# A change to a kernel

A Trainium2 kernel in raw Bass. Each change is traced through the code before it is run; then its result is given, and at the end why.

## The inputs

From the reference program:

~~~python
kernel_name = 'mk_adaln_d1_jaxref_r8_8e65b1'
~~~

The reference program's inputs, by name, type and shape:

~~~text
L0_attn_x: float32 [4, 1024, 128]
L0_attn_Wq: float32 [128, 128]
L0_attn_Wk: float32 [128, 128]
L0_attn_Wv: float32 [128, 128]
L0_attn_Wf: float32 [16, 128]
L0_attn_Wg1: float32 [8, 128]
L0_attn_Wg2: float32 [128, 8]
L0_attn_ln_w: float32 [128]
L0_attn_Wo: float32 [128, 128]
L0_ffn_router_w: float32 [8, 128]
L0_ffn_expert_bias: float32 [8]
L0_ffn_w1: float32 [8, 256, 128]
L0_ffn_w3: float32 [8, 256, 128]
L0_ffn_w2: float32 [8, 128, 256]
L0_ffn_sw1: float32 [2, 256, 128]
L0_ffn_sw3: float32 [2, 256, 128]
L0_ffn_sw2: float32 [2, 128, 256]
L0_c: float32 [4, 128]
L0_wmod: float32 [128, 768]
~~~

## The kernel

This version passes the check below. Parts that the changes do not touch are left out, as marked.

~~~python
from contextlib import ExitStack
import concourse.bass as bass
from concourse import mybir
ALU = mybir.AluOpType
ACT = mybir.ActivationFunctionType
AX = mybir.AxisListType
F32 = mybir.dt.float32
F32R = mybir.dt.float32r
I32 = mybir.dt.int32
U32 = mybir.dt.uint32
P = 128
TB = 512
NT = TB // P
# ... lines 14 to 20 left out
        self.eng, self.sem, self.before, self.n = eng, sem, before, 0
# ... lines 22 to 25 left out
def rsqrt(dve, link, y, x, t, s):
    link(dve.tensor_scalar(t.bitcast(I32), x.bitcast(I32), 1, None, ALU.logical_shift_right))
    link(dve.tensor_scalar(y.bitcast(I32), t.bitcast(I32), -1, RSQRT_SEED, ALU.mult, ALU.add))
    link(dve.tensor_tensor(t, x, y, ALU.mult))
    link(dve.scalar_tensor_tensor(t, t, -0.5, y, ALU.mult, ALU.mult))
    link(dve.scalar_tensor_tensor(y, t, 1.5, y, ALU.add, ALU.mult))
    root = 0.375 ** 0.5
    link(dve.scalar_tensor_tensor(t, x, root, y, ALU.mult, ALU.mult))
    link(dve.tensor_tensor(s, t, y, ALU.mult))
    link(dve.scalar_tensor_tensor(t, s, -1.25 / root, s, ALU.add, ALU.mult))
    link(dve.scalar_tensor_tensor(y, t, 1.875, y, ALU.add, ALU.mult))
# ... lines 37 to 42 left out
def build(nc, x, cmod, attw, wg12, w13T, w2T, bias, consts, ids, tiles, pads, H, out):
    B, N, D = x.shape
    HD = D // H
    NEXP = bias.shape[0]
# ... lines 47 to 49 left out
    NB = B * N // TB
# ... lines 51 to 58 left out
    NQ = 2 * H
# ... lines 60 to 67 left out
    with ExitStack() as ctx:
        def sb(name, shape, dt=F32):
            return ctx.enter_context(nc.sbuf_tensor(name, shape, dt))
        def sem(name):
            return ctx.enter_context(nc.semaphore(name))
        def parts(whole, *widths):
            ends = [sum(widths[:n + 1]) for n in range(len(widths))]
            return [whole[:, e - w:e] for e, w in zip(ends, widths)]
        consts_sb = sb("consts_sb", list(consts.shape))
        ident, head_ones, center, before, ones, mean_col, expert_no, keep, region = \
            parts(consts_sb, P, H, P, P, P, 1, NEXP, NB, NEXP)
        ids_sb = sb("ids_sb", [P, 2, NB * NT], I32)
        tiles_sb = sb("tiles_sb", [1, NTILE + NEXP])
        tile_no, one_row = tiles_sb[:, 0:NTILE], tiles_sb[:, NTILE:NTILE + NEXP]
        spread_v = sb("spread_v", [P, HD, P], F32R)
        gather_v = sb("gather_v", [P, 2, NQ])
        cmod_sb = sb("cmod_sb", [P, B + 6 * P])
        c_sb, wmod_sb = parts(cmod_sb, B, 6 * P)
        sc = sb("sc", [P, B])
        sc_wide = sb("sc_wide", [P, B, P])
        shift1 = sb("shift1", [P, NB])
        scale1 = sb("scale1", [P, NB])
        shift2 = sb("shift2", [P, NB])
        scale2 = sb("scale2", [P, NB])
        gain_b = sb("gain_b", [P, B, P])
        w2_gain = sb("w2_gain", [P, B, NF1, P])
        watt = sb("watt", [P, 5, P])
        watt_hi = sb("watt_hi", [P, 5, P], F32R)
        watt_lo = sb("watt_lo", [P, 5, P], F32R)
        attw_sb = sb("attw_sb", [P, 4 * P + H + 1 + NEXP])
        wqkv_sb, wf_sb, wo_sb, lnw_sb, rw_sb = parts(attw_sb, 3 * P, H, P, 1, NEXP)
        wg_sb = sb("wg_sb", [HD, 2 * P])
        wg1_sb, wg2_sb = parts(wg_sb, P, P)
        wo_ln = sb("wo_ln", [P, P])
        wo_c = sb("wo_c", [P, B, P])
        w13_hi = sb("w13_hi", [P, NFF, NC * 2 * P], F32R)
        w13_lo = sb("w13_lo", [P, NFF, NC * 2 * P], F32R)
        w2_sb = sb("w2_sb", [P, NFF, NC, P])
        bias_sb = sb("bias_sb", [P, NEXP])
        xall = sb("xall", [P, NB * NT, P])
        bn = sb("bn", [P, NB * NT, 6])
        mv = sb("mv", [P, NB * NT, 2])
        var1 = sb("var1", [P, NB * NT])
        rstd1 = sb("rstd1", [P, NB * NT])
        nmr1 = sb("nmr1", [P, NB * NT])
        tmp1 = sb("tmp1", [P, NB * NT])
        xn1 = sb("xn1", [P, NT, P])
        hT = sb("hT", [P, TB])
        hT_hi = sb("hT_hi", [P, TB], F32R)
        hT_lo = sb("hT_lo", [P, TB], F32R)
        decay, gate, qT, khat = (sb(n, [P, 2, TB]) for n in ("decay", "gate", "qT", "khat"))
        kT = sb("kT", [P, TB])
        vT = sb("vT", [P, TB])
        vT_hi = sb("vT_hi", [P, TB], F32R)
# ... lines 122 to 129 stand in the diff
        S = sb("S", [P, HD, TB])
        qS = sb("qS", [P, HD - 1, TB])
        og = sb("og", [P, TB])
        oc_sq = sb("oc_sq", [P, TB])
        carrier = sb("carrier", [P, 6])
        base = sb("base", [P, NEXP])
        bn2 = sb("bn2", [P, NT, 6])
        mv2 = sb("mv2", [P, NT, 2])
        nmr2 = sb("nmr2", [P, NT])
        xn2 = sb("xn2", [P, NT, P])
        h2 = sb("h2", [P, 2, NT, ROW])
        h2T_hi = sb("h2T_hi", [P, TB], F32R)
        h2T_lo = sb("h2T_lo", [P, TB], F32R)
        hot = sb("hot", [P, 2, NT, NEXP])
        both = sb("both", [P, NT, NEXP])
        top = sb("top", [P, NT, 8])
        dif = sb("dif", [P, NT])
        wt = sb("wt", [P, 2, NB * NT])
        tanh_d = sb("tanh_d", [P, NT])
        chosen = sb("chosen", [P, 2, NT, NEXP])
        target_i = sb("target_i", [P, 2, 2, NT], I32)
        work = sb("work", [P, NFF * TB])
        w13 = work[:, 0:NSH * TB].rearrange("p (e n) -> p e n", n=TB)
        w13_in = work[:, (NFF - 2) * TB:].rearrange("p (e n) -> p e n", n=TB)
        G, silu, shared, h2T = parts(work, NF1 * TB, NC * TB, TB, TB)
        G = G.rearrange("p (c n) -> p c n", n=TB)
        silu = silu.rearrange("p (c n) -> p c n", n=TB)
        shared = shared.rearrange("p (t n) -> p t n", n=P)
        gain_a, gsign, gabs = (a[:, :].rearrange("p (b n) -> p b n", n=P) for a in
                               (og, oc_sq, xn2[:, :, :].rearrange("p t n -> p (t n)")))
        counts = sb("counts", [1, NEXP])
        ntiles_i = sb("ntiles_i", [1, NEXP], I32)
        ntiles = sb("ntiles", [1, NEXP])
        last = sb("last", [1, NEXP])
        jump = sb("jump", [1, NEXP])
        pad_row = sb("pad_row", [1, NEXP], I32)
        past, skip = (a[0:1, :, :].rearrange("p a n -> p (a n)")[:, 0:NTILE * NEXP].rearrange("p (j e) -> p j e", e=NEXP)
                      for a in (gate, qS[:, 0:2, :]))
        tile_sum = sb("tile_sum", [1, 2, NTILE])
        tile_row = sb("tile_row", [1, NTILE], I32)
        tile_expert = sb("tile_expert", [1, NTILE + BEHIND_D], I32)
        h2_spare = S[:, :, :].rearrange("p v n -> p (v n)")[:, 0:2 * NT * ROW].rearrange("p (k t w) -> p k t w", k=2, w=ROW)
        rows, y_sb, t_silu = (a.rearrange("p (u n) -> p u n", n=n) for a, n in zip(
            parts(S[:, :, :].rearrange("p v n -> p (v n)"), U * ROW, U * P, 2 * HID), (ROW, P, HID)))
        t_G = decay[:, :, :].rearrange("p a (r n) -> p (a r) n", n=HID)
        t_GT = qS[:, 0:2, :].rearrange("p a (r n) -> p (a r) n", n=HID)
        t_hi, t_lo = (a[:, :].rearrange("p (r n) -> p r n", n=P) for a in (vT_hi, vT_lo))
        y_in = [a[:, 0:NB, :].bitcast(F32) for a in (w13_hi, w13_lo)]
        total = S
        diag = [a.rearrange("p (k t n) -> p k t n", t=NT, n=P) for a in
                (*parts(work, *[2 * TB] * 5), *parts(w2_gain[:, :, :, :].rearrange("p b c n -> p (b c n)"), *[2 * TB] * 2),
                 qT[:, :, :].rearrange("p a n -> p (a n)"))]
        ff = [ctx.enter_context(nc.psum_tensor(f"ff{n}", [P, TB], F32)) for n in range(4)]
        ybank = ctx.enter_context(nc.psum_tensor("ybank", [P, TB], F32))
        at = [ctx.enter_context(nc.psum_tensor(f"at{n}", [P, TB], F32)) for n in range(2)]
# ... lines 185 to 191 stand in the diff
        s_sc = sem("s_sc")
        s_scw = sem("s_scw")
        s_gather = sem("s_gather")
        s_mod = sem("s_mod")
        s_rows = sem("s_rows")
        s_watt = sem("s_watt")
        s_watt_hi = sem("s_watt_hi")
        s_watt_lo = sem("s_watt_lo")
        s_gains = sem("s_gains")
        s_ready = sem("s_ready")
        s_w13_in = [sem(f"s_w13_in{n}") for n in range(2)]
        s_w13_hi = sem("s_w13_hi")
        s_w13_lo = sem("s_w13_lo")
        s_st1 = sem("s_st1")
        s_xn1 = sem("s_xn1")
        s_t1 = sem("s_t1")
        s_hT = sem("s_hT")
        s_hT_hi = sem("s_hT_hi")
        s_hT_lo = sem("s_hT_lo")
        s_proj = sem("s_proj")
        s_act = sem("s_act")
        s_ksq = sem("s_ksq")
        s_v_hi = sem("s_v_hi")
        s_v_lo = sem("s_v_lo")
        s_decay = sem("s_decay")
        s_n2 = sem("s_n2")
        s_n2c = sem("s_n2c")
        s_norm = sem("s_norm")
        s_rnw = sem("s_rnw")
        s_rnT = sem("s_rnT")
        s_khat = sem("s_khat")
        s_vb = sem("s_vb")
        s_qS = sem("s_qS")
        s_q7 = sem("s_q7")
        s_red = sem("s_red")
        s_og = sem("s_og")
        s_sq = sem("s_sq")
        s_musq = sem("s_musq")
        s_out = sem("s_out")
        s_var = sem("s_var")
        s_varc = sem("s_varc")
        s_var2 = sem("s_var2")
        s_rs = sem("s_rs")
        s_x2 = sem("s_x2")
# ... lines 236 to 295 left out
        def on(f, b, *a):
            if 0 <= b < NB:
                f(b, *a)
# ... lines 299 to 302 left out
        def squares(b):
            return (x_sq_end, t_sq_end, mu_end) if b == NB - 1 else (x_sq, t_sq, mu)
# ... lines 305 to 308 left out
        def pair_of(b, n):
            return (abank, bbank) if b > NB - 3 and n % 2 == 0 else (ff[0], ff[1])
        def down_bank(b):
            return obank if b == NB - 2 else ff[0]
# ... lines 313 to 315 left out
        def projected(b, n):
            return abank if b else (abank, bbank, at[1], obank, bbank)[n]
# ... lines 318 to 377 left out
        def _(pe):
# ... lines 379 to 384 left out
            for n, j in enumerate((0, 1, 3, 4)):
                ins = pe.matmul(ff[0][:, n * B:(n + 1) * B], wmod_sb[:, j * P:(j + 1) * P], sc[:, :], start=True, stop=True)
            ins.then_inc(s_mod, 1)
            pe.wait_ge(ld["attw"], LD["attw"])
            pe.matmul(bbank[:, 0:P], wg1_sb[:, :], wg2_sb[:, :], start=True, stop=True).then_inc(s_mod, 1)
            def by_row(bank, j):
                pe.wait_ge(s_scw, 1)
                pe.wait_ge(s_ready, 1)
                for b in range(B):
                    ins = pe.matmul(bank[:, b * P:(b + 1) * P], sc_wide[:, b, :], wmod_sb[:, j * P:(j + 1) * P],
# ... lines 395 to 412 left out
            def k_norms(b):
# ... lines 414 to 416 left out
                wait(pe, s_var2, b - 2)
                for t in range(NT):
                    ins = pe.matmul(x_sq[:, t * H:(t + 1) * H], ksq[:, t * P:(t + 1) * P], head_ones[:, :],
# ... lines 420 to 428 left out
            def spread(b, v):
                if v == 0:
                    wait(pe, s_v_hi, b + 1)
                    wait(pe, s_v_lo, b + 1)
                wait(pe, s_scan[half(v)], scans(b, v) - 1)
                pe.matmul(at[half(v)][:, :], spread_v[:, v, :], vT_hi[:, :], start=True, stop=False)
                pe.matmul(at[half(v)][:, :], spread_v[:, v, :], vT_lo[:, :], start=False, stop=True).then_inc(s_vb, 1)
# ... lines 436 to 450 left out
            def project_out(b, rows_out):
                bank = at[0] if b == NB - 1 else bbank
# ... lines 453 to 457 left out
                for t in range(NT):
                    ins = pe.matmul(bank[:, t * P:(t + 1) * P], og[:, t * P:(t + 1) * P], wo_c[:, b // BPB, :],
                                    start=True, stop=True)
                ins.then_inc(s_out, 1)
            def means(b, chains, routed):
                sq, _, mean = squares(b)
                wait(pe, s_og, b + 1)
                if b < NB - 1:
                    wait(pe, s_rs, RSQRT_STEPS * chains)
                    wait(pe, s_var2, b)
# ... lines 468 to 472 left out
                for t in range(NT):
                    ins = pe.matmul(sq[:, NT * H + t:NT * H + t + 1], oc_sq[:, t * P:(t + 1) * P], mean_col[:, :],
                                    start=True, stop=True)
                ins.then_inc(s_var, 1)
            def transpose_x2(b, residuals):
                bank = at[1] if b == NB - 1 else bbank
# ... lines 479 to 484 left out
                for t in range(NT):
                    ins = pe.transpose(bank[:, t * P:(t + 1) * P], xn2[:, t, :], ident[:, :])
                ins.then_inc(s_t2, 1)
            def logits(b):
                wait(pe, s_h2T, b + 1)
                wait(pe, s_rt, RT_STEPS * b)
                if b < NB - 1:
                    wait(pe, s_rs, RSQRT_STEPS * (b + 4))
                    wait(pe, s_var2, b + 1)
                else:
                    wait(pe, s_tgt, TGT_STEPS * b)
                for t in range(NT):
                    ins = pe.matmul(lg[:, t * NEXP:(t + 1) * NEXP], h2T[:, t * P:(t + 1) * P], rw_sb[:, :],
                                    start=True, stop=True)
                ins.then_inc(s_logit, 1)
            def transpose_back(b):
                bank = at[0] if b == NB - 1 else abank if b == NB - 2 else bbank
# ... lines 502 to 506 left out
                for t in range(NT):
                    ins = pe.transpose(bank[:, t * P:(t + 1) * P], h2T[:, t * P:(t + 1) * P], ident[:, :])
                ins.then_inc(s_hb, 1)
            def positions(b):
# ... lines 511 to 513 left out
                pe.matmul(pos[:, 0:NEXP], before[:, :], flat[:, 0:NEXP], start=True, stop=True)
                pe.matmul(pos[:, NEXP:], ones[:, :], flat[:, :], start=True, stop=False)
                pe.matmul(pos[:, NEXP:NT * NEXP], before[:, :], flat[:, NEXP:], start=False, stop=False)
                for t in range(2, NT + 1):
                    ins = pe.matmul(pos[:, t * NEXP:], ones[:, :], flat[:, 0:(NT + 1 - t) * NEXP],
                                    start=False, stop=(t == NT))
                ins.then_inc(s_pos, 1)
            def up(b, n):
# ... lines 522 to 529 left out
                if pair_of(b, n)[0] is ff[0]:
# ... lines 531 to 536 left out
                    ins = split3(pair_of(b, n)[j][:, :], w13_hi[:, e, w], w13_lo[:, e, w], h2T_hi[:, :], h2T_lo[:, :])
                ins.then_inc(s_f1, 1)
            def down(b):
                wait(pe, s_G, NF1 * (b + 1))
                if b == 0:
                    pe.wait_ge(s_w2g, B)
                for t in range(NT):
                    for n in range(NF1):
                        ins = pe.matmul(down_bank(b)[:, t * P:(t + 1) * P], hidden(b, n)[:, t * P:(t + 1) * P],
                                        w2_gain[:, b // BPB, n, :], start=(n == 0), stop=(n == NF1 - 1))
                ins.then_inc(s_f2, 1)
            pe.wait_ge(ld["consts"], LD["consts"])
            transpose_x1(0)
            pe.wait_ge(s_watt_hi, 1)
            pe.wait_ge(s_watt_lo, 1)
            project(0, 0)
            project(0, 1)
            k_norms(0)
            project(0, 2)
            project(0, 3)
            transpose_rn(0)
            def first_period():
                spread(0, 0)
                project(0, 4)
                spread(0, 1)
                transpose_x1(1)
                by_row(ff[1], 2)
                spread(0, 2)
                project(1, 0)
                spread(0, 3)
                by_row(ff[0], 5)
                project(1, 1)
                k_norms(1)
                spread(0, 4)
                project(1, 2)
                spread(0, 5)
                project(1, 3)
                spread(0, 6)
                project(1, 4)
                spread(0, 7)
                gather(0, 0)
                transpose_rn(1)
                pe.wait_ge(s_wog, 1)
                pe.wait_ge(s_act, 5)
                pe.matmul(bbank[:, :], center[:, :], xn2[:, :, :].rearrange("p t n -> p (t n)"), start=True, stop=True) \
# ... lines 582 to 588 stand in the diff
                on(spread, i, 2)
                on(project, i + 1, 1)
                on(gather, i - 1, 1)
                on(k_norms, i + 1)
                on(up, i - 3, 3)
                on(spread, i, 3)
                on(means, i - 1, i + 1, i - 2)
                on(project_out, i - 1, i - 2)
                on(spread, i, 4)
                on(project, i + 1, 2)
                on(down, i - 3)
                on(spread, i, 5)
                on(transpose_x2, i - 2, i)
                on(project, i + 1, 3)
                on(logits, i - 2)
                on(spread, i, 6)
                on(spread, i, 7)
                on(up, i - 2, 0)
# ... lines 607 to 612 stand in the diff
                on(gather, i, 0)
            def drain():
                a, b, c = NB - 3, NB - 2, NB - 1
                transpose_x2(b, b + 1)
                up(a, 2)
                gather(c, 1)
                logits(b)
                transpose_back(b)
                means(c, 0, 0)
                project_out(c, 0)
                positions(b)
                up(a, 3)
                down(a)
                up(b, 0)
                up(b, 1)
                transpose_x2(c, 0)
                up(b, 2)
                logits(c)
                transpose_back(c)
                up(b, 3)
                positions(c)
                up(c, 0)
                up(c, 1)
                down(b)
                up(c, 2)
                up(c, 3)
                down(c)
            first_period()
            for i in range(1, NB):
                period(i)
            drain()
            pe.wait_ge(s_shared, NB)
            pe.wait_ge(s_table, 1)
            pe.wait_ge(s_w13_lo, NFF)
            w_hi = w13_hi[:, NSH:, :].rearrange("p e n -> p (e n)")
            w_lo = w13_lo[:, NSH:, :].rearrange("p e n -> p (e n)")
            w_2 = w2_sb[:, NSH:, :, :].rearrange("p e c n -> p (e c n)")
            experts = []
            def rows_T(q, u):
                j = q * U + u
                wait(pe, s_trow[u], 16 * q + 16)
                wait(pe, s_thi, j - 1)
                wait(pe, s_tlo, j - 1)
                pe.transpose(at[u % 2][:, 0:P], rows[:, u, 0:P], ident[:, :]).then_inc(s_tr, 1)
            def first(q, u):
# ... lines 658 to 663 left out
                pe.matmul(ff[u % 2][:, :], t_lo[:, u % RING, :], w_hi[:, w], start=True, stop=False)
                pe.matmul(ff[u % 2][:, :], t_hi[:, u % RING, :], w_hi[:, w], start=False, stop=False)
                pe.matmul(ff[u % 2][:, :], t_hi[:, u % RING, :], w_lo[:, w], start=False, stop=True).then_inc(s_tf1, 1)
            def G_T(q, u):
# ... lines 668 to 670 left out
                for c in range(NC):
                    ins = pe.transpose(ff[2 + u % 2][:, c * P:(c + 1) * P], t_G[:, u % RING, c * P:(c + 1) * P], ident[:, :])
                ins.then_inc(s_tGt, 1)
            def second(q, u, turn):
                j = q * U + u
                e = experts[BEHIND_D + j - turn // LOAD * LOAD * U]
                bank = (ybank, obank)[u % 2]
                wait(pe, s_tGT, j + 1)
                wait(pe, s_ty, j - 1)
                for c in range(NC):
                    ins = pe.matmul(bank[:, 0:P], t_GT[:, u % RING, c * P:(c + 1) * P],
# ... lines 682 to 716 left out
        def _(act):
            act.wait_ge(ld["mod"], LD["mod"])
            act.activation(sc[:, :], c_sb[:, :], ACT.Silu).then_inc(s_sc, 1)
            def normalise_x1(b):
                wait(act, s_st1, min(b, 3) + 1)
                wait(act, s_t1, b)
                for t in range(NT):
                    col = b * NT + t
                    ins = act.activation(xn1[:, t, :], xall[:, col, :], ACT.Identity, bias=nmr1[:, col:col + 1],
                                         scale=rstd1[:, col:col + 1])
# ... lines 727 to 768 left out
            def square_mean(b):
                wait(act, s_var, b + 1)
                wait(act, s_varc, b)
                act.activation(mean_sq[:, :], squares(b)[2], ACT.Square).then_inc(s_musq, 1)
            def widen_norms(b):
                wait(act, s_rs, RSQRT_STEPS * (b + 1))
                wait(act, s_rnT, b)
                act.activation(rn_wide[:, :, :, :], rn.rearrange("p (t h) -> p t h", h=H).unsqueeze(3)
                               .broadcast_to([P, NT, H, HD]), ACT.Copy).then_inc(s_rnw, 1)
# ... lines 778 to 784 left out
            def modulate_2(b):
# ... lines 786 to 789 left out
                bank = at[1] if b == NB - 1 else bbank
                act.activation(h2T[:, :], bank[:, :], ACT.Identity, bias=shift2[:, b:b + 1], scale=scale2[:, b:b + 1]) \
# ... lines 792 to 796 left out
            def take_rows(b):
                bank = at[0] if b == NB - 1 else abank if b == NB - 2 else bbank
# ... lines 799 to 806 left out
                for k in range(2):
                    ins = act.activation(token_rows(b)[:, k, :, 0:P], bank[:, :].rearrange("p (t n) -> p t n", n=P), ACT.Copy)
# ... lines 809 to 839 left out
            def first_period():
# ... lines 841 to 852 left out
                act.activation(wo_c[:, :, :], bbank[:, :].rearrange("p (b n) -> p b n", n=P), ACT.Copy).then_inc(s_woc, 1)
# ... lines 854 to 933 left out
            def silu_rows(q, u):
# ... lines 935 to 937 left out
                act.activation(t_silu[:, u % 2, :], ff[u % 2][:, 0:HID], ACT.Silu).then_inc(s_tsilu, 1)
            def take_y(q, u):
# ... lines 940 to 942 left out
                act.activation(y_sb[:, u, :], (ybank, obank)[u % 2][:, 0:P], ACT.Copy).then_inc(s_ty, 1)
# ... lines 944 to 962 left out
        def _(pool):
# ... lines 964 to 975 left out
            def query(b, v):
# ... lines 977 to 980 left out
                pool.tensor_tensor(qS[:, v, :], S[:, v, :], qT[:, b % 2, :], ALU.mult).then_inc(s_qS, 1)
            def add_shared(b):
                wait(pool, s_shared, b + 1)
                x_b = xall[:, b * NT:(b + 1) * NT, :]
                pool.tensor_tensor(x_b, x_b, shared[:, :, :], ALU.add).then_inc(s_xsh, 1)
# ... lines 986 to 989 left out
            def scatter(b, first, last):
                if first == 0:
# ... lines 992 to 994 left out
                    pool.tensor_tensor(carrier[:, 2:3], keep[:, 0:1], keep[:, 0:1], ALU.mult).then_inc(s_car, 1)
# ... lines 996 to 1004 left out
            def weights(b):
                wait(pool, s_tanh, b + 1)
                for k, sign in enumerate((0.5, -0.5)):
                    ins = pool.tensor_scalar(wt[:, k, b * NT:(b + 1) * NT], tanh_d[:, :], sign, 0.5, ALU.mult, ALU.add)
# ... lines 1009 to 1014 left out
            def gain_w2():
# ... lines 1016 to 1018 left out
                for k in range(B):
                    pool.tensor_tensor(w2_gain[:, k, :, :], w2, gain_b[:, k, :].unsqueeze(1).broadcast_to([P, NF1, P]), ALU.mult) \
# ... lines 1021 to 1025 left out
            for k in range(2):
                ins = pool.tensor_copy(gather_v[:, k, k * H:(k + 1) * H], head_ones[:, :])
# ... lines 1028 to 1075 left out
                on(add_shared, i - 3)
                on(split_v, i + 1)
            def drain():
                a, b, c = NB - 3, NB - 2, NB - 1
                query(c, 5)
                query(c, 6)
                weights(a)
                number_rows(a)
                scatter(a, 0, 4)
                score_gap(b)
                scatter(a, 4, 8)
                weights(b)
                number_rows(b)
                scatter(b, 0, 1)
                split_h2(b)
                scatter(b, 1, 5)
                add_shared(a)
                scatter(b, 5, 8)
                split_h2(c)
                score_gap(c)
                weights(c)
                number_rows(c)
                scatter(c, 0, 8)
                add_shared(b)
                add_shared(c)
            first_period()
            for i in range(1, NB):
                period(i)
            drain()
            def body(q, start, end):
                for u in range(U):
                    j = q * U + u
                    wait(pool, s_tcar, j)
                    wait(pool, s_ty, j + 1)
                    wait(pool, s_trow[u], 16 * q + 16)
                    pool.tensor_tensor(carrier[:, 3:4], keep[:, 0:1], keep[:, 0:1], ALU.mult).then_inc(s_tcar, 1)
                    pool.indirect_dma_start(
                        out=y_dram[:, :], out_offset=bass.IndirectOffsetOnAxis(ap=rows[:, u, P:P + 1].bitcast(I32), axis=0),
                        in_=y_sb[:, u, :], in_offset=None).then_inc(s_yrow[u], 16)
            turns(pool, body)
        @block.vector
        def _(dve):
            link = Chain(dve, s_set, 0)
            def raw_statistics(a, b):
# ... lines 1120 to 1134 stand in the diff
            statistics_1(0, NT)
            dve.wait_ge(s_mod, 1)
            m = ff[0]
            for n, dst, one in ((0, shift1, 0.0), (1, scale1, 1.0), (2, shift2, 0.0), (3, scale2, 1.0)):
                ins = dve.tensor_scalar(dst[:, :].rearrange("p (b k) -> p b k", k=BPB),
                                        m[:, n * B:(n + 1) * B].unsqueeze(2).broadcast_to([P, B, BPB]), one, None, ALU.add)
            ins.then_inc(s_ready, 1)
            dve.wait_ge(ld["attw"], LD["attw"])
            dve.tensor_copy(watt[:, 0:3, :].rearrange("p w n -> p (w n)"), wqkv_sb)
            dve.tensor_copy(watt[:, 3, :].rearrange("p (h k) -> p h k", k=HD), wf_sb[:, :].unsqueeze(2).broadcast_to([P, H, HD]))
            dve.wait_ge(s_mod, 2)
            link(dve.tensor_copy(watt[:, 4, :], bbank[:, 0:P]))
            dve.nop().then_inc(s_watt, 1)
            dve.wait_ge(s_sc, 1)
            dve.tensor_copy(sc_wide[:, :, :], sc[:, :].unsqueeze(2).broadcast_to([P, B, P])).then_inc(s_scw, 1)
            dve.wait_ge(s_watt_hi, 1)
            dve.tensor_tensor(watt_lo[:, :, :], watt[:, :, :], watt_hi[:, :, :].bitcast(F32), ALU.subtract) \
                .then_inc(s_watt_lo, 1)
            dve.wait_ge(s_hT_hi, 1)
            dve.tensor_tensor(hT_lo[:, :], hT[:, :], hT_hi[:, :].bitcast(F32), ALU.subtract).then_inc(s_hT_lo, 1)
            dve.wait_ge(ld["x1"], LD["x1"])
            raw_statistics(NT, 2 * NT)
            statistics_1(NT, 2 * NT)
            dve.wait_ge(ld["consts"], LD["consts"])
            dve.tensor_copy(spread_v[:, :, :].rearrange("p v (h k) -> p v h k", k=HD),
                            ident[:, :].rearrange("p (h v) -> p v h", v=HD).unsqueeze(3).broadcast_to([P, HD, H, HD]))
            dve.tensor_copy(base[:, :], region[:, :])
            link(dve.memset(tile_expert[:, :], 0))
            def gains(n, bank, dst, sign, size):
                g = bank[:, :].rearrange("p (b n) -> p b n", n=P)
                dve.wait_ge(s_rows, n + 1)
                dve.tensor_scalar(sign, g, 0.0, 2.0, ALU.is_ge, ALU.mult)
                link(dve.tensor_scalar(size, g, -1.0, 0.25, ALU.mult, ALU.max))
                link(dve.tensor_tensor(size, size, g, ALU.max))
                link(dve.scalar_tensor_tensor(dst[:, :, :], sign, -1.0, size, ALU.add, ALU.mult))
                dve.nop().then_inc(s_gains, 1)
            def fold_gain_a():
                link(dve.tensor_scalar(wo_ln[:, :], wo_sb[:, :], lnw_sb[:, 0:1], None, ALU.mult))
                link(dve.tensor_tensor(xn2[:, :, :], gain_a[:, :, :], wo_ln[:, :].unsqueeze(1).broadcast_to([P, B, P]), ALU.mult))
                dve.nop().then_inc(s_wog, 1)
            table = [1, NTILE, NEXP]
            def pads_known(link):
                link(dve.tensor_copy(pad_row[:, :], base[0:1, :]))
                dve.nop().then_inc(s_prow, 1)
            def count_tiles(link):
                link(dve.tensor_tensor(counts[:, :], base[0:1, :], region[0:1, :], ALU.subtract))
                link(dve.tensor_scalar(ntiles_i[:, :], counts[:, :], float(P - 1), None, ALU.add))
                link(dve.tensor_scalar(ntiles_i[:, :], ntiles_i[:, :], P.bit_length() - 1, None, ALU.logical_shift_right))
                link(dve.tensor_copy(ntiles[:, :], ntiles_i[:, :]))
                link(dve.tensor_tensor_scan(last[:, :], one_row, ntiles[:, :], 0.0, ALU.mult, ALU.add))
                link(dve.tensor_scalar(jump[:, :], ntiles[:, :], float(-P), float(REG), ALU.mult, ALU.add))
            def tiles_past(link):
                link(dve.tensor_tensor(past[:, :, :], tile_no.unsqueeze(2).broadcast_to(table),
                                       last[:, :].unsqueeze(1).broadcast_to(table), ALU.is_ge))
                link(dve.tensor_tensor(skip[:, :, :], past[:, :, :], jump[:, :].unsqueeze(1).broadcast_to(table), ALU.mult))
            def table_of_tiles(link):
                link(dve.tensor_reduce(tile_sum[:, 0, :], past[:, :, :], AX.X, ALU.add))
                link(dve.tensor_reduce(tile_sum[:, 1, :], skip[:, :, :], AX.X, ALU.add))
                link(dve.tensor_scalar(tile_expert[:, BEHIND_D:], tile_sum[:, 0, :], float(NEXP - 1), None, ALU.min))
                link(dve.scalar_tensor_tensor(tile_row[:, :], tile_no, float(P), tile_sum[:, 1, :], ALU.mult, ALU.add))
# ... lines 1195 to 1197 left out
            lg_te = lg.rearrange("p (t e) -> p t e", e=NEXP)
            found_te = found.bitcast(U32).rearrange("p (t e) -> p t e", e=8)
            def update(b, v):
# ... lines 1201 to 1203 left out
                dve.tensor_tensor(at[half(v)][:, :], at[half(v)][:, :], khat[:, b % 2, :], ALU.mult).then_inc(s_upd[half(v)], 1)
            def scan(b, v):
# ... lines 1206 to 1214 left out
                dve.tensor_tensor_scan(S[:, v, :], decay[:, b % 2, :], at[half(v)][:, :], before_it, ALU.mult, ALU.add) \
                    .then_inc(s_scan[half(v)], 1)
            def last_query(b):
# ... lines 1218 to 1220 left out
                dve.tensor_tensor(khat[:, b % 2, :], S[:, HD - 1, :], qT[:, b % 2, :], ALU.mult).then_inc(s_q7, 1)
            def gate_o(b):
# ... lines 1223 to 1226 left out
                dve.scalar_tensor_tensor(og[:, :], gate[:, b % 2, :], 1.0, obank[:, :], ALU.add, ALU.mult).then_inc(s_og, 1)
            def clamp_norms(b):
                wait(dve, s_n2, b + 1)
                wait(dve, s_musq, b - 1)
                dve.tensor_scalar(x_sq[:, 0:NT * H], x_sq[:, 0:NT * H], 1e-24, None, ALU.max).then_inc(s_n2c, 1)
            def o_variance(b):
                wait(dve, s_var, b + 1)
                wait(dve, s_musq, b + 1)
                ovar = squares(b)[0][:, NT * H:NT * H + NT]
                dve.scalar_tensor_tensor(ovar, ovar, 4e-5, mean_sq[:, :], ALU.add, ALU.subtract).then_inc(s_varc, 1)
            def roots(n, a, z, norms, ovars, vars2):
                wait(dve, s_n2c, norms)
                wait(dve, s_varc, ovars)
                wait(dve, s_var2, vars2)
                wait(dve, s_xn2, vars2 - 1)
                if a == 0:
                    wait(dve, s_rnw, min(n, NB))
                sq, spare, _ = squares(ovars - 1)
                rsqrt(dve, Chain(dve, s_rs, RSQRT_STEPS * n), rsq[:, a:z], sq[:, a:z], spare[:, a:z], rtmp[:, a:z])
            def widen_norms(b):
                wait(dve, s_rnT, b)
                dve.tensor_copy(rn_wide[:, :, :, :], rn.rearrange("p (t h) -> p t h", h=H).unsqueeze(3)
                                .broadcast_to([P, NT, H, HD])).then_inc(s_rnw, 1)
            def normalise_k(b):
                wait(dve, s_rnT, b + 1)
                wait(dve, s_red, 2 * (b - 1))
                dve.tensor_tensor(khat[:, b % 2, :], abank[:, :], kT[:, :], ALU.mult).then_inc(s_khat, 1)
            def residual(b):
                wait(dve, s_out, b + 1)
                bank = at[0] if b == NB - 1 else bbank
                for t in range(NT):
                    o = bank[:, t * P:(t + 1) * P]
                    xt = xall[:, b * NT + t, :]
                    ins = dve.scalar_tensor_tensor(xt, o, orstd[:, t:t + 1], xt, ALU.mult, ALU.add)
                ins.then_inc(s_x2, 1)
            def statistics_2(b):
                dve.wait_ge(s_x2, b + 1)
                wait(dve, s_st2, b)
                dve.memset(carrier[:, 0:1], 0.0)
                link = Chain(dve, s_st, 2 * b)
                for t in range(NT):
                    ins = dve.bn_stats(bn2[:, t, :], xall[:, b * NT + t, :])
                link(ins)
                dve.memset(carrier[:, 1:2], 0.0)
                for t in range(NT):
                    ins = dve.bn_aggr(mv2[:, t, :], bn2[:, t, :])
# ... lines 1273 to 1279 stand in the diff
            def choose(b):
                link = Chain(dve, s_rt, RT_STEPS * b)
                wait(dve, s_logit, b + 1)
                wait(dve, s_tgt, TGT_STEPS * b)
                link(dve.tensor_tensor(lg_te, lg_te, bias_sb[:, :].unsqueeze(1).broadcast_to(wide), ALU.add))
                wait(dve, s_dif, b)
                dve.memset(carrier[:, 4:5], 0.0)
                for t in range(NT):
                    ins = dve.max(top[:, t, :], lg_te[:, t, :])
                link(ins)
                dve.memset(carrier[:, 5:6], 0.0)
                for t in range(NT):
                    ins = dve.max_index(found_te[:, t, :], top[:, t, :], lg_te[:, t, :])
                link(ins)
                link(dve.tensor_tensor(hot[:, :, :, :], expert_no[:, :].unsqueeze(1).unsqueeze(1).broadcast_to(pair),
                                       found_te[:, :, 0:2].rearrange("p t k -> p k t").unsqueeze(3).broadcast_to(pair), ALU.is_equal))
                assert link.n == RT_STEPS - 1
            def mark(b):
                wait(dve, s_rt, RT_STEPS * b + RT_STEPS - 1)
                wait(dve, s_pos, b)
                dve.tensor_reduce(both[:, :, :], hot[:, :, :, :].rearrange("p k t e -> p t e k"), AX.X, ALU.add) \
                    .then_inc(s_early, 1)
                dve.nop().then_inc(s_rt, 1)
            def targets(b):
                link = Chain(dve, s_tgt, TGT_STEPS * b)
                wait(dve, s_pos, b + 1)
                place = pos[:, 0:NT * NEXP].rearrange("p (t e) -> p t e", e=NEXP)
                link(dve.tensor_tensor(place, place, base[:, :].unsqueeze(1).broadcast_to(wide), ALU.add))
                dve.tensor_tensor(base[:, :], base[:, :], pos[:, NT * NEXP:], ALU.add).then_inc(s_base, 1)
                link(dve.tensor_tensor(chosen[:, :, :, :], hot[:, :, :, :], place.unsqueeze(1).broadcast_to(pair), ALU.mult))
                wait_scatter(dve, b - 2)
                dve.tensor_reduce(target_i[:, b % 2, :, :], chosen[:, :, :, :], AX.X, ALU.max).then_inc(s_target, 1)
                wait(dve, s_base, b + 1)
                dve.nop().then_inc(s_tgt, 1)
            def product(b, n):
                if b < NB - 1:
                    wait(dve, s_f2, b)
                wait(dve, s_silu, NF1 * b + n + 1)
                dve.tensor_tensor(hidden(b, n), pair_of(b, n)[1][:, :], silu[:, n % NC, :], ALU.mult).then_inc(s_G, 1)
            clamp_norms(0)
            roots(0, 0, NT * H, 1, 0, 0)
            widen_norms(0)
            normalise_k(0)
            def first_period():
                update(0, 0)
                scan(0, 0)
                update(0, 1)
                dve.wait_ge(ld["xrest"], LD["xrest"])
                raw_statistics(2 * NT, 4 * NT)
                update(0, 2)
# ... lines 1330 to 1340 stand in the diff
                update(0, 5)
                scan(0, 5)
                gains(0, ff[1], gain_a[:, :, :], gsign[:, :, :], gabs[:, :, :])
                update(0, 6)
                scan(0, 6)
                fold_gain_a()
                normalise_k(1)
            def period(i):
                if i == 1:
                    raw_statistics(4 * NT, 6 * NT)
                if i == 2:
                    gains(1, ff[0], gain_b[:, :, :], *(work[:, k * TB:(k + 1) * TB].rearrange("p (b n) -> p b n", n=P)
                                                       for k in range(NF1, NF1 + NC)))
                on(update, i - 1, 7)
                on(update, i, 0)
# ... lines 1356 to 1361 stand in the diff
                on(gate_o, i - 1)
                on(update, i, 2)
                on(scan, i, 2)
# ... lines 1365 to 1380 stand in the diff
                on(scan, i, 5)
                on(choose, i - 2)
                on(update, i, 6)
                on(mark, i - 2)
                on(statistics_2, i - 1)
                on(product, i - 2, 0)
                on(scan, i, 6)
                on(normalise_k, i + 1)
                on(targets, i - 2)
                on(variance_2, i - 1)
                if i == NB - 1:
                    roots(i + 2, NT * H + NT, NSQ, NB, i, i)
                    offset_2(i - 1)
                on(product, i - 2, 1)
            def drain():
                a, b, c = NB - 3, NB - 2, NB - 1
                link = Chain(dve, s_tab, 0)
                update(c, 7)
                scan(c, 7)
                last_query(c)
                product(a, 2)
                gate_o(c)
                choose(b)
                mark(b)
                o_variance(c)
                roots(NB + 2, NT * H, NT * H + NT, NB, NB, c)
                targets(b)
                residual(c)
                product(a, 3)
                statistics_2(c)
                variance_2(c)
                roots(NB + 3, NT * H + NT, NSQ, NB, NB, NB)
                offset_2(c)
                product(b, 0)
                product(b, 1)
                product(b, 2)
                choose(c)
                mark(c)
                product(b, 3)
                targets(c)
                pads_known(link)
                count_tiles(link)
                product(c, 0)
                tiles_past(link)
                product(c, 1)
# ... lines 1426 to 1438 left out
            def gated(q, u):
# ... lines 1440 to 1442 left out
                dve.tensor_tensor(t_G[:, u % RING, :], ff[u % 2][:, HID:2 * HID], t_silu[:, u % 2, :], ALU.mult) \
                    .then_inc(s_tG, 1)
            def take_GT(q, u):
# ... lines 1446 to 1448 left out
                dve.tensor_copy(t_GT[:, u % RING, :], ff[2 + u % 2][:, 0:HID]).then_inc(s_tGT, 1)
# ... lines 1450 to 1460 left out
            def diagonals(b):
                for k in range(2):
                    ins = dve.tensor_tensor(diag[b][:, k, :, :], ident[:, :].unsqueeze(1).broadcast_to([P, NT, P]),
                                            wt[:, k, b * NT:(b + 1) * NT].unsqueeze(2).broadcast_to([P, NT, P]), ALU.mult)
                ins.then_inc(s_diag, 1)
            def gain_sum(b):
                dve.wait_ge(s_sum, b + 1)
                dve.tensor_tensor(total[:, b, :].rearrange("p (t n) -> p t n", n=P),
                                  sum_banks[b % len(sum_banks)][:, :].rearrange("p (t n) -> p t n", n=P),
                                  gain_b[:, b // BPB, :].unsqueeze(1).broadcast_to([P, NT, P]), ALU.mult).then_inc(s_fin, 1)
            def add_x(b):
                dve.wait_ge(s_fin, b + 1)
                x_b = xall[:, b * NT:(b + 1) * NT, :]
                dve.tensor_tensor(x_b, total[:, b, :].rearrange("p (t n) -> p t n", n=P), x_b, ALU.add).then_inc(s_out3, 1)
# ... lines 1475 to 1483 left out
def gathered_order(H, HD):
    return [h * HD + half * (HD // 2) + n for n in range(HD // 2) for half in range(2) for h in range(H)]
def constants(H, HD, NEXP, NB, BPB):
    import numpy as np
    p = np.arange(P)
    parts = [
        np.eye(P),
        p[:, None] // HD == np.arange(H)[None, :],
# ... lines 1492 to 1499 left out
    return np.concatenate([np.asarray(a, np.float32) for a in parts], axis=1)
# ... lines 1501 to 1510 left out
def kernel(L0_attn_x, L0_attn_Wq, L0_attn_Wk, L0_attn_Wv, L0_attn_Wf, L0_attn_Wg1, L0_attn_Wg2, L0_attn_ln_w,
# ... lines 1512 to 1518 left out
    H = L0_attn_Wf.shape[0]
    NEXP, HID = L0_ffn_w1.shape[:2]
    NC = HID // P
    order = gathered_order(H, D // H)
# ... lines 1523 to 1528 left out
    arrays = {
# ... lines 1530 to 1537 left out
        "consts": constants(H, D // H, NEXP, B * N // TB, N // TB),
# ... lines 1539 to 1548 left out
    args.append(H)
# ... lines 1550 to 1553 left out
~~~

## The check

Each version is built for the chip and then run in the instruction-level simulator with its race detector on. The run must end, and the outputs must be finite and agree with the reference within bounds. A version can fail by a data race, a semaphore race, a deadlock, NaN or inf, wrong values, a read of memory that it has not written, or a refusal by the build. The simulator fills memory that was never written with NaN and refuses most reads of bytes that still belong to an earlier tile.

## Change 1, to the kernel above

~~~diff
--- before.py
+++ after.py
@@ -122,8 +122,9 @@
         vT_lo = sb("vT_lo", [P, TB], F32R)
         ksq = sb("ksq", [P, TB])
         NSQ = NT * H + 2 * NT
-        rsq = sb("rsq", [P, NSQ])
-        rtmp = sb("rtmp", [P, NSQ])
+        NLATE = (NB - 3) * NT
+        rsq = sb("rsq", [P, NSQ + NLATE])
+        rtmp = sb("rtmp", [P, NSQ + NLATE])
         rn, orstd, rstd2 = parts(rsq, NT * H, NT, NT)
         mean_sq = sb("mean_sq", [P, NT])
         rn_wide = sb("rn_wide", [P, NT, H, HD])
@@ -185,7 +186,7 @@
         obank = ctx.enter_context(nc.psum_tensor("obank", [P, TB], F32))
         abank, bbank = ff[2], ff[3]
         sum_banks = ff
-        x_sq, t_sq, lg, pos, found, mu = parts(ybank, NSQ, NSQ, NT * NEXP, (NT + 1) * NEXP, NT * 8, NT)
+        x_sq, t_sq, lg, pos, found, mu = parts(ybank, NSQ + NLATE, NSQ + NLATE, NT * NEXP, (NT + 1) * NEXP, NT * 8, NT)
         x_sq_end, t_sq_end, mu_end = parts(obank, NSQ, NSQ, NT)
         ld = {n: sem("ld_" + n) for n in ("consts", "mod", "attw", "x0", "x1", "xrest", "w13", "w2", "table")}
         s_set = sem("s_set")
@@ -582,7 +583,8 @@
                     .then_inc(s_woc, 1)
                 transpose_x1(2)
             def period(i):
-                on(spread, i, 0)
+                if i != 2:
+                    on(spread, i, 0)
                 on(up, i - 3, 2)
                 on(project, i + 1, 0)
                 on(spread, i, 1)
@@ -607,6 +609,8 @@
                 on(project, i + 1, 4)
                 on(positions, i - 2)
                 on(transpose_rn, i + 1)
+                if i == 1:
+                    spread(i + 1, 0)
                 on(up, i - 2, 1)
                 on(transpose_back, i - 2)
                 on(transpose_x1, i + 2)
@@ -1120,15 +1124,23 @@
                 for t in range(a, b):
                     ins = dve.bn_stats(bn[:, t, :], xall[:, t, :])
                 link(ins)
-            def statistics_1(a, b, bank=None):
-                var, spare = (var1[:, a:b], tmp1[:, a:b]) if bank is None else (bank[:, 0:b - a], bank[:, b - a:2 * (b - a)])
+            def statistics_1(a, b):
                 for t in range(a, b):
                     ins = dve.bn_aggr(mv[:, t, :], bn[:, t, :])
                 link(ins)
-                link(dve.tensor_scalar(var, mv[:, a:b, 1], 1e-5, None, ALU.add))
-                rsqrt(dve, link, rstd1[:, a:b], var, spare, tmp1[:, a:b])
+                link(dve.tensor_scalar(var1[:, a:b], mv[:, a:b, 1], 1e-5, None, ALU.add))
+                rsqrt(dve, link, rstd1[:, a:b], var1[:, a:b], tmp1[:, a:b], tmp1[:, a:b])
                 dve.scalar_tensor_tensor(nmr1[:, a:b], mv[:, a:b, 0], -1.0, rstd1[:, a:b], ALU.mult, ALU.mult) \
                     .then_inc(s_st1, 1)
+            def late_variances(a, b):
+                for t in range(a, b):
+                    ins = dve.bn_aggr(mv[:, t, :], bn[:, t, :])
+                link(ins)
+                link(dve.tensor_scalar(x_sq[:, NSQ:NSQ + b - a], mv[:, a:b, 1], 1e-5, None, ALU.add))
+            def late_offsets(a, b):
+                root = rsq[:, NSQ:NSQ + b - a]
+                link(dve.tensor_copy(rstd1[:, a:b], root))
+                dve.scalar_tensor_tensor(nmr1[:, a:b], mv[:, a:b, 0], -1.0, root, ALU.mult, ALU.mult).then_inc(s_st1, 1)
             dve.memset(x_sq[:, NT * H:], 1.0)
             dve.wait_ge(ld["x0"], LD["x0"])
             raw_statistics(0, NT)
@@ -1273,7 +1285,7 @@
                 link(ins)
             def variance_2(b):
                 wait(dve, s_st, 2 * b + 2)
-                dve.tensor_scalar(squares(b)[0][:, NT * H + NT:], mv2[:, :, 1], 1e-5, None, ALU.add).then_inc(s_var2, 1)
+                dve.tensor_scalar(squares(b)[0][:, NT * H + NT:NSQ], mv2[:, :, 1], 1e-5, None, ALU.add).then_inc(s_var2, 1)
             def offset_2(b):
                 wait(dve, s_xn2, b)
                 dve.scalar_tensor_tensor(nmr2[:, :], mv2[:, :, 0], -1.0, rstd2[:, :], ALU.mult, ALU.mult).then_inc(s_st2, 1)
@@ -1330,11 +1342,12 @@
                 scan(0, 1)
                 scan(0, 2)
                 dve.wait_ge(s_act, 5)
-                statistics_1(2 * NT, 3 * NT, bbank)
+                late_variances(2 * NT, 3 * NT)
                 update(0, 3)
                 clamp_norms(1)
                 scan(0, 3)
-                roots(1, 0, NSQ, 2, 0, -1)
+                roots(1, 0, NSQ + NT, 2, 0, -1)
+                late_offsets(2 * NT, 3 * NT)
                 update(0, 4)
                 scan(0, 4)
                 widen_norms(1)
@@ -1356,6 +1369,8 @@
                 on(scan, i - 1, 7)
                 on(scan, i, 0)
                 on(last_query, i - 1)
+                if i == 1:
+                    raw_statistics(6 * NT, 7 * NT)
                 on(update, i, 1)
                 on(product, i - 3, 2)
                 on(scan, i, 1)
@@ -1365,16 +1380,18 @@
                 on(update, i, 3)
                 on(product, i - 3, 3)
                 on(scan, i, 3)
+                if i == 1:
+                    raw_statistics(7 * NT, NB * NT)
+                    late_variances(3 * NT, NB * NT)
                 on(o_variance, i - 1)
                 on(clamp_norms, i + 1)
-                roots(i + 1, 0, NSQ, min(i + 2, NB), i, i - 1)
+                roots(i + 1, 0, NSQ + (NLATE if i == 1 else 0), min(i + 2, NB), i, i - 1)
+                if i == 1:
+                    late_offsets(3 * NT, NB * NT)
                 on(offset_2, i - 2)
                 on(residual, i - 1)
                 on(update, i, 4)
                 on(scan, i, 4)
-                if i == 1:
-                    raw_statistics(6 * NT, NB * NT)
-                    statistics_1(3 * NT, NB * NT, ff[1])
                 if i == 2:
                     dve.wait_ge(ld["table"], LD["table"])
                 on(update, i, 5)
~~~

### Trace

1. Hunks in order.
 - `rsq`, `rtmp` grow by `NLATE = (NB - 3) * NT` columns.
 - `x_sq`, `t_sq` in `ybank` grow likewise, and the later views shift.
 - PE: `spread(2, 0)` moves from the head of period 2 to the tail of period 1.
 - `statistics_1` loses its bank argument. `late_variances` (writes `x_sq[:, NSQ:]`) and `late_offsets` (`rstd1`, `nmr1`, `s_st1`) are new.
 - `variance_2` is bounded by `NSQ`.
 - First period: late variances for block 2, wider `roots(1, ...)`, then offsets.
 - Period 1: block 6 statistics after `last_query`. Block 7 statistics and late variances come before `o_variance`, with wider roots and offsets after. The old block on `ff[1]` goes.

2. Sizes. The `diag` list holds 5+2+1 = 8 entries, which fits NB = 8. `last_query` uses `HD - 1` and spread runs to 7, so HD = 8, H = 16. NT = 4, so NSQ = 64+8 = 72 and NLATE = 20. `ybank` takes 92+92+9·NEXP+32+4 = 220+9·NEXP of 512 columns, which holds to NEXP = 32. `past` needs NTILE·NEXP within 1024 columns; the lines fixing NTILE are left out. SBUF growth is 160 bytes per partition. `rn, orstd, rstd2` keep their offsets.

3. Who writes the new columns first? `dve.memset(x_sq[:, NT * H:], 1.0)` now covers 64..91. In the first period `late_variances(8, 12)` writes 72..75 and `roots(1, 0, 76, ...)` reads 0..75. In period 1 `late_variances(12, 32)` writes 72..91 and roots reads 0..91. `t_sq` is written by the shift before it is read. `squares(-1)` and `squares(0)` both choose `x_sq`, so the 72-wide end view is never sliced to 92. Values and bounds close.

4. Operand legality: each root instruction has one PSUM input beside `rsq` or `rtmp` in SBUF. `tensor_tensor(s, t, y)` reads t from PSUM and y from SBUF. `late_offsets` reads only SBUF. The old `variance_2` slice `NT * H + NT:` would have become 24 wide against 4, and the new bound `:NSQ` stops that.

5. Offsets: the last root step is linked before `late_offsets` starts. `rstd1` is copied under `link`, then `nmr1` increments `s_st1`. The count runs stats(0)=1, stats(1)=2, block 2=3, the rest=4, matching `wait(act, s_st1, min(b, 3) + 1)`. Block 2's increment now follows `roots(1)`, which needs `k_norms(1)`. Could ACT sit in `normalise_x1(2)` before producing the squares for `k_norms(1)`? ACT's order there is left out. On PE, `transpose_x1(2)` ends the first period, well after `k_norms(1)`, so no cycle shows.

6. Statistics: `raw_statistics(24, 28)` and `raw_statistics(28, 32)` both run before `late_variances(12, 32)`, and 16..24 come at period 1's start. Rows 8..16 were done in the first period. All `bn` rows exist, and the `xrest` wait precedes them.

7. Moved spread: `spread(2, 0)` waits for `s_v_hi`, `s_v_lo` = 3 and for the previous scan of its `at` bank. With v=0 sharing a half with v=6, that is scan(1, 6), which DVE reaches after `spread(1, 6)`; that spread is earlier in PE order. `project(2, 2)`, the source of v, precedes the moved call, and `spread(1, 7)` has already read the old `vT_hi`. Pool's `split_v(2)` ends its period 1. Could Pool need `gather(1, 0)` first? That gather now follows the spread, and Pool's period body is left out, though `query(c, 5)` opening the drain suggests the late queries fall in the next period. No printed cycle.

8. PSUM banks. The old late statistics sat in `bbank` behind `s_act` 5 and in `ff[1]`. The new writes go to `ybank`, which PE also writes in `k_norms` and `means`, and ACT reads through `mu` in `square_mean`. The Trainium skill on PSUM says two engines on one bank and quadrant collide even at disjoint columns, so guards must go by bank. Does each new write have one?

9. Period 1 by hand. PE order is `k_norms(2)`, `up` skipped, `spread(1, 3)`, `means(0, 2, -1)`. DVE order is `update(1, 3)`, `scan(1, 3)`, `raw_statistics`, `late_variances(12, 32)`, `o_variance(0)`. The update consumes `spread(1, 3)`; its wait lines are left out, but it reads what that spread produces. Matmuls complete in program order, so `k_norms(2)` is behind DVE: that pair closes.

10. `means(0)` comes after `spread(1, 3)`. Its printed waits are `s_og` ≥ 1, met by `gate_o(0)` early in the period, `s_rs` ≥ 2·RSQRT_STEPS, met by the first period's roots, and `s_var2` ≥ 0. None follows `late_variances`. In the other direction, DVE waits for `s_var` only inside `o_variance(0)`, one call after the write. PE therefore writes `x_sq[:, 64:68]` while DVE may write `x_sq[:, 72:92]`: same bank, all quadrants, no edge either way. ACT's `square_mean(0)` reading `mu` is likewise held off only by the `s_musq` wait in `o_variance`.

11. Does the kernel elsewhere tolerate such a pair? `clamp_norms` waits `s_musq` of the earlier block although `mu` and its columns are disjoint. `logits` waits `s_rs` and `s_var2` although `lg` is disjoint from `x_sq`. `variance_2` sits after `targets`, which waits `s_pos`. These waits serve no byte overlap, only bank exclusion. The five omitted lines in `means` could hold another wait, but a printed signal after `late_variances` and before `o_variance` exists only in `s_set`, DVE's own chain.

12. First period: `late_variances(8, 12)` follows scan(0, 2) and the `s_act` 5 wait. PE reaches `k_norms(1)` after `spread(0, 3)`, which needs only an earlier scan, so it need not wait for DVE. DVE meets `s_n2` only in the later `clamp_norms(1)`. `s_var2` with b-2 = -1 is no wait. This is the same unordered pair on `ybank`, met earlier, subject to three omitted lines of `k_norms`.

13. Weighing: arithmetic, counts and extents hold, and the moved spread shows no cycle. The unguarded DVE writes to `ybank` against `k_norms(1)` and `means(0)` have no ordering in the printed lines. Whether they overlap in time depends on schedule, but a check by ordering would report them. The forecast is a data race of the PSUM bank kind, first at `late_variances` in the first period.

Verdict before the run: it fails with a data race (chance of passing: 27 in 100).

### Result

The version failed with a data race.

~~~text
PsumBankConflict: PSUM bank conflict (core 0): PE WRITE(ybank) and the earlier DVE WRITE(ybank) both use PSUM bank 4, partitions 0-31, and nothing orders them: the earlier instruction is DVE instruction #83 and engine PE is only synchronized with DVE instructions through #77.
Prior Instruction I-8626 : DVE TensorScalarPtr wait:S[s_set]>=28 out=[dt.float32@ybank_set+72:[[512, 128], [1, 4]]] in=[dt.float32@mv_set+17:[[64, 128], [2, 4]], 0.00001] op0=AluOpType.add reverse0=False op1=AluOpType.bypass reverse1=False apply_transpose=False is_tensor_scalar_addr=False is_scalar_tensor_tensor=False is_tensor_tensor_scan=False negate_second_output=False  update:S[s_set]++1
Current Instruction I-1347 :  PE Matmult wait:S[s_rs]>=9 out=[dt.float32@ybank_set:[[512, 128], [1, 16]]] in=[dt.float32@consts_sb_set+128:[[553, 128], [1, 16]], dt.float32@ksq_set:[[512, 128], [1, 128]]] start_tensor_calc=True stop_tensor_calc=True tile_size=(128, 128) tile_position=(0, 0) 
~~~

## Trying a fix

Step 12 found it: DVE #83 is `late_variances(8, 12)` writing `ybank` column 72, and I-1347 is `k_norms(1)`; PE knows DVE through #77. Step 10 names the twin against `means(0)`. Both writes must follow the DVE waits on `s_n2`, `s_var`, `s_musq`, yet precede `roots`.

~~~diff
--- before.py
+++ after.py
@@ -1343,7 +1343,7 @@
                 scan(0, 2)
                 dve.wait_ge(s_act, 5)
-                late_variances(2 * NT, 3 * NT)
                 update(0, 3)
                 clamp_norms(1)
+                late_variances(2 * NT, 3 * NT)
                 scan(0, 3)
                 roots(1, 0, NSQ + NT, 2, 0, -1)
@@ -1383,7 +1383,8 @@
                 if i == 1:
                     raw_statistics(7 * NT, NB * NT)
-                    late_variances(3 * NT, NB * NT)
                 on(o_variance, i - 1)
                 on(clamp_norms, i + 1)
+                if i == 1:
+                    late_variances(3 * NT, NB * NT)
                 roots(i + 1, 0, NSQ + (NLATE if i == 1 else 0), min(i + 2, NB), i, i - 1)
                 if i == 1:
~~~

`clamp_norms(1)` puts the first write behind `k_norms(1)`; `o_variance(0)` and `clamp_norms(2)` put the second behind `means(0)`, `square_mean(0)` and `k_norms(2)`. Later PE writes wait for `s_rs` from `roots`, likely also in the left-out lines of `k_norms`. No count or size changes, and none of the awaited work needs the late variances. The moved `spread(2, 0)` and the late offsets against left-out ACT and Pool order remain the risk, judged smaller than the cure. Chance of passing: 85 in 100.

The patched version passed the check.

The run confirms no race in the simulator; the patched version was not run on a chip. It cures by ordering and keeps the whole change, giving up the late writes' overlap with PE. Neither hunk was tested alone. The first write needs only `s_n2`, not all three waits. "None of the awaited work needs the late variances" holds only for each write against its own waits: `k_norms(2)`, which the second write awaits, needs block 2's, made earlier. The next `k_norms` wait is a guess, since its lines are left out; the message shows only that of `k_norms(1)`.

## Why change 1 failed

The rule that decides the case, in the message and in the Trainium skill's page on PSUM, goes by bank and partitions, so disjoint columns do not help. The kernel before the change put block 2's late statistics in `bbank` behind `dve.wait_ge(s_act, 5)`, and in the first period touched `x_sq` only after `wait(dve, s_n2, b + 1)`.

The results on a chip could be wrong if the accesses overlap in time (not run): the PSUM page reports `PSUM_COLLISION`, and colliding VectorE writes mostly dropped.

The trace in hindsight. The forecast was right. Step 12 decided it. It rested on omitted `k_norms` lines; the message shows a wait there, `s_rs` of 9, too early to help. Step 10 names a second pair, which no run reported by itself; the patched version orders it as well.

Step 4 is false in "each root instruction has one PSUM input beside `rsq` or `rtmp`". The first two of the nine read a single tensor, and the eighth reads `s` (`rtmp`) twice and no PSUM. Its conclusion of legality survives.

Step 11 is false in "These waits serve no byte overlap" as far as it covers `s_pos`: `targets` itself reads `pos` after that wait. The need for bank exclusion stands without it.

Step 7 guessed `half`, which is left out. The patched version leaves the moved spread alone and passed, so the deadlock doubts of steps 5 and 7 close for that version in the simulator.

To carry over. When scratch values move into spare columns of a PSUM bank that another engine also reads or writes, check that a wait orders the new access after that engine's previous one and that a later signal holds back its next one, by bank and quadrant rather than by column.
